# A change to a kernel

A Trainium2 kernel in raw Bass. Each change is traced through the code before it is run; then its result is given, and at the end why.

## The inputs

From the reference program:

~~~python
kernel_name = 'mk_metaformer_d1_conv_nchw768_r4_2f63f2'
_drawn_inputs = setup_inputs
def setup_inputs(seed: int=0):
    np.random.seed(seed)
    _w = jnp.asarray
    def _rec_inputs():
        import jax
        import jax.numpy as jnp
        _gk = jax.random.key(seed)
        x = -0.0002221 + 1 * jax.random.normal(jax.random.fold_in(_gk, 1), (8, 192, 16, 16), jnp.float32)
        return x
    x = _rec_inputs()
    def _L0_conv_setup():
        import jax, jax.numpy as jnp
        import numpy as np
        K = 7
        PAD = K // 2
        EPS = 1e-12
        def _offsets():
            offs = []
            offs += [(i, i) for i in range(K)]
            offs += [(i, K // 2) for i in range(K)]
            offs += [(i, K - 1 - i) for i in range(K)]
            offs += [(K // 2, i) for i in range(K)]
            return offs
        key = jax.random.key(seed)
        k1, k2, k3 = jax.random.split(key, 3)
        B, C, H, W = (8, 192, 16, 16)
        OUT_C = 192
        feature = jax.random.normal(k1, (B, C, H, W), dtype=jnp.float32)
        conv_w = jax.random.normal(k2, (OUT_C, C + 4 * K), dtype=jnp.float32) * 0.02
        conv_b = jax.random.normal(k3, (OUT_C,), dtype=jnp.float32) * 0.02
        return {'feature': feature, 'conv_w': conv_w, 'conv_b': conv_b}
    _L0_conv_all = _L0_conv_setup()
    _L0_conv_in = {k: v for k, v in _L0_conv_all.items() if k in ('conv_w', 'conv_b')}
    del _L0_conv_all
    def _L0_ffn_setup():
        import jax, jax.numpy as jnp
        import numpy as np
        E = 8
        TOP_K = 2
        CAP_RATIO = 1.2
        key = jax.random.key(seed)
        k1, k2, k3, k4 = jax.random.split(key, 4)
        B, L, D, H = (2, 512, 192, 512)
        x = jax.random.normal(k1, (B, L, D), dtype=jnp.float32)
        Wg = jax.random.normal(k2, (D, E), dtype=jnp.float32) * 0.02
        W1 = jax.random.normal(k3, (E, D, 2 * H), dtype=jnp.float32) * 0.02
        W2 = jax.random.normal(k4, (E, H, D), dtype=jnp.float32) * 0.02
        return {'x': x, 'Wg': Wg, 'W1': W1, 'W2': W2}
    _L0_ffn_all = _L0_ffn_setup()
    _L0_ffn_in = {k: v for k, v in _L0_ffn_all.items() if k in ('Wg', 'W1', 'W2')}
    del _L0_ffn_all
    return {'x': x, 'L0_conv_conv_w': _L0_conv_in['conv_w'], 'L0_conv_conv_b': _L0_conv_in['conv_b'], 'L0_ffn_Wg': _L0_ffn_in['Wg'], 'L0_ffn_W1': _L0_ffn_in['W1'], 'L0_ffn_W2': _L0_ffn_in['W2']}
def setup_inputs(seed=0):
    import zlib
    import numpy as np
    out = dict(_drawn_inputs(seed))
    spreads = {}
    factors = {'L0_conv_conv_b': 2.894, 'L0_ffn_Wg': 5.361, 'L0_ffn_W1': 4.639, 'L0_ffn_W2': 4.642}
    for name, (base, spread) in spreads.items():
        noise = np.random.default_rng([zlib.crc32(name.encode()), seed]).standard_normal(out[name].shape)
        drawn = base * np.exp(spread * noise) if base else spread * noise
        out[name] = jnp.asarray(drawn.astype(out[name].dtype))
    for name, factor in factors.items():
        out[name] = (out[name] * factor).astype(out[name].dtype)
    return out
~~~

## The kernel

This version passes the check below. Parts that the changes do not touch are left out, as marked.

~~~python
from contextlib import ExitStack
import numpy as np
import concourse.bass as bass
from concourse import mybir
F32 = mybir.dt.float32
F32R = mybir.dt.float32r
BF16 = mybir.dt.bfloat16
U32 = mybir.dt.uint32
I32 = mybir.dt.int32
ALU = mybir.AluOpType
ACT = mybir.ActivationFunctionType
AX_X = mybir.AxisListType.X
P = 128
IMAGES, C, SIDE = 8, 192, 16
PIXELS = SIDE * SIDE
TOKENS = IMAGES * PIXELS
CB = C - P
TILES = 4
GROUP = TILES * P
GROUPS = TOKENS // GROUP
K = 7
PAD = K // 2
NCORR = 4 * K
REACH = PAD * SIDE + PAD
SPAN = 2 * REACH + 1
SEEN = P + REACH
WIN = P + 2 * REACH
SKEW = WIN + 1
E, TOPK, H = 8, 2, 512
CAP = int(1.2 * TOKENS / E)
CHUNK = CAP + CAP % 2
CHUNKS = [(0, CHUNK), (CHUNK, 2 * CHUNK)]
USED = TOPK * CHUNK
SLOT_TILES = -(-USED // P)
# ... lines 35 to 39 left out
ROW = ROW_B2 + CB
NH = H // P
NW = C + 2 * E
TABLE = E * SLOT_TILES
C_IDENT = 0
C_UPPER = C_IDENT + P
C_IOTA = C_UPPER + P
C_MASK = C_IOTA + P
C_TOK = C_MASK + TILES * NCORR
# ... lines 49 to 83 left out
def metaformer_kernel(nc, x, conv_wt, conv_w, wg, w1, w2, consts, out):
    gram_dram = nc.dram_tensor("gram_dram", [GROUPS, TILES, P * SKEW], F32, kind="Internal").ap()
    rows_dram = nc.dram_tensor("rows_dram", [TOKENS, ROW], F32, kind="Internal").ap()
    with ExitStack() as ctx:
        def sb(name, shape, dt=F32):
            return ctx.enter_context(nc.sbuf_tensor(name, shape, dt))
        def sem(name):
            return ctx.enter_context(nc.semaphore(name))
        bank = [ctx.enter_context(nc.psum_tensor(f"bank{i}", [P, 512], F32)) for i in range(2)]
        low = ctx.enter_context(nc.psum_tensor("low", [P, 1024], F32))
        bank += [low[:, 0:512], low[:, 512:1024]]
        bank.append(ctx.enter_context(nc.psum_tensor("bank4", [P, 512], F32)))
        both = ctx.enter_context(nc.psum_tensor("both", [P, 1024], F32))
        bank += [both[:, 0:512], both[:, 512:1024]]
        bank.append(ctx.enter_context(nc.psum_tensor("bank7", [P, 512], F32)))
        conv_out = [o[:, :].rearrange("p (t n) -> p t n", t=TILES) for o in (both, both, low, both)]
        cst = sb("cst", [P, C_ALL])
        ident = cst[:, C_IDENT:C_IDENT + P]
        iota = cst[:, C_IOTA:C_IOTA + P]
        mask = cst[:, C_MASK:C_TOK].rearrange("p (t n) -> p t n", t=TILES)
# ... lines 104 to 106 left out
        before = sb("before", [P, P], BF16)
# ... lines 108 to 111 left out
        conv_a = sb("conv_a", [P, NW])
        conv_b = sb("conv_b", [CB + NCORR + 1, NW])
# ... lines 114 to 119 left out
        NT = GROUPS * TILES
        xt = sb("xt", [P, NT, C])
        f = pair("f", [P, TILES, C])
        fc = pair("fc", [P, TILES, CB + NCORR + 1])
        ct = sb("ct", [CB + NCORR + 1, GROUP])
        gram = pair("gram", [P, TILES, WIN])
        near = pair("near", [P, TILES, SPAN])
        picked = sb("picked", [P, TILES, NCORR])
# ... lines 128 to 135 left out
        q_a = sb("q_a", [P, NT])
        shift_a = sb("shift_a", [P, NT])
        norm = sb("norm", [P, NT])
        inv_norm = sb("inv_norm", [P, NT])
# ... lines 140 to 151 left out
        seen = sb("seen", [P, GROUPS, TOPK * E], BF16)
# ... lines 153 to 169 left out
        raw_2 = [sb(f"raw_2{b}", [P, NH * C]) for b in range(2)]
        hi_a = [sb(f"hi_a{b}", [P, 2 * H], F32R) for b in range(2)]
        hi_b = [sb(f"hi_b{b}", [P, 2 * H], F32R) for b in range(2)]
        w_2 = [sb(f"w_2{b}", [P, NH, 2, C], F32R) for b in range(2)]
        lo_a = [sb(f"lo_a{b}", [P, 2 * H], F32R) for b in range(2)]
        lo_b = [sb(f"lo_b{b}", [P, 2 * H], F32R) for b in range(2)]
        rows = [sb(f"rows{b}", [P, SLOT_TILES, ROW]) for b in range(2)]
        arg = sb("arg", [P, SLOT_TILES])
        th = sb("th", [P, SLOT_TILES])
# ... lines 179 to 185 stand in the diff
        sil = [sb(f"sil{b}", [P, CHUNK]) for b in range(2)]
        act = [sb(f"act{b}", [P, CHUNK]) for b in range(3)]
        ah = sb("ah", [P, NH, USED], F32R)
        al = sb("al", [P, NH, USED], F32R)
        y_part = pair("y_part", [P, C])
        y = sb("y", [P, SLOT_TILES, C])
        x_in = [sem(f"x_in{g}") for g in range(GROUPS)]
        cst_in = sem("cst_in"); conv_in = sem("conv_in"); gate_in = sem("gate_in")
        w_in = [sem(f"w_in{b}") for b in range(2)]
# ... lines 195 to 200 stand in the diff
        near_in = [sem(f"near_in{b}") for b in range(2)]
        corr_ready = sem("corr_ready"); c_turned = sem("c_turned"); ct_ready = sem("ct_ready")
        conv_done = sem("conv_done"); x1_ready = sem("x1_ready"); x1_out = sem("x1_out")
        var_b = sem("var_b"); sqrt_b = sem("sqrt_b"); tn_ready = sem("tn_ready")
        sums_done = sem("sums_done"); centered = sem("centered"); back_done = sem("back_done"); router_ready = sem("router_ready")
        picked_ready = sem("picked_ready"); spots_ready = sem("spots_ready"); table_done = sem("table_done")
        rows_out = sem("rows_out"); source_ready = sem("source_ready");
        choice_ready = sem("choice_ready"); place_done = sem("place_done"); tn_half = sem("tn_half")
        seen_ready = sem("seen_ready"); shift_ready = sem("shift_ready"); slot_ready = sem("slot_ready")
        w_hi = sem("w_hi"); w_lo = sem("w_lo"); rows_turned = sem("rows_turned")
        x_hi = sem("x_hi"); x_lo = sem("x_lo"); h_done = sem("h_done");
        sil_ready = sem("sil_ready"); act_ready = sem("act_ready")
        a_hi = sem("a_hi"); a_lo = sem("a_lo")
        arg_ready = sem("arg_ready"); th_ready = sem("th_ready"); wt_ready = sem("wt_ready")
        y_done = sem("y_done"); y_half = sem("y_half"); y_ready = sem("y_ready"); added = sem("added")
# ... lines 216 to 218 left out
        def pieces(b):
            r2, w2 = raw_2[b][:, :].rearrange("p (k n) -> p k n", k=NH), w_2[b]
            halves = [slice(0, H), slice(H, 2 * H)]
            return ([(raw_b[b][:, h], hi_b[b][:, h], lo_b[b][:, h]) for h in halves]
                    + [(raw_a[b][:, h], hi_a[b][:, h], lo_a[b][:, h]) for h in halves]
                    + [(r2[:, k, :], w2[:, k, 0, :], w2[:, k, 1, :]) for k in (slice(0, NH // 2), slice(NH // 2, NH))])
        TABLE_AT = TILES * TOPK * E
# ... lines 226 to 232 stand in the diff
            if go == 0:
                return 0, FRONT_TILES, 0, FRONT_TILES * P, bank[7], 0
            return FRONT_TILES, SLOT_TILES, FRONT_TILES * P, USED, bank[6], REST_B
        Y_BANK = [4, 5, 2, 3, 4]
# ... lines 237 to 245 left out
        def _(sp):
            xv = x.rearrange("(t p) c -> p t c", p=P)
            ov = out[0:TOKENS, :].rearrange("(t p) c -> p t c", p=P)
            def load_x(g):
                tiles = slice(g * TILES, (g + 1) * TILES)
                sp.dma_start(xt[:, tiles, :], xv[:, tiles, :]).then_inc(x_in[g], 16)
            load_x(0)
            load_x(1)
            sp.dma_start(cst[:, :], consts).then_inc(cst_in, 16)
# ... lines 255 to 260 left out
            sp.dma_start(conv_a[:, 0:C], conv_wt[0:P, :]).then_inc(conv_in, 16)
            sp.dma_start(conv_b[:, 0:C], conv_wt[P:, :]).then_inc(conv_in, 16)
            def load_weights(e, b):
                w1e = w1[bass.ds(e, 1), :, :].rearrange("e k n -> (e k) n")
                w2e = w2[bass.ds(e, 1), :, :].rearrange("e (k p) n -> (e p) k n", p=P)
                sp.dma_start(raw_b[b][0:CB, :], w1e[P:C, :]).then_inc(w_in[b], 16)
                sp.dma_start(raw_b[b][CB:P, :], w1e[P:C, :]).then_inc(w_in[b], 16)
                sp.dma_start(raw_a[b][:, :], w1e[0:P, :]).then_inc(w_in[b], 16)
                sp.dma_start(raw_2[b][:, :].rearrange("p (k n) -> p k n", k=NH), w2e).then_inc(w_in[b], 16)
            def gram_round(g):
                b, turn = g % 2, g // 2
                for h in range(2):
                    sp.wait_ge(gram_sb, 2 * g + h + 1)
                    sp.dma_start(gram_dram[g, 2 * h:2 * h + 2, 0:P * WIN].rearrange("t (p w) -> p t w", w=WIN),
                                 gram[b][:, 2 * h:2 * h + 2, :]).then_inc(gram_out[h][b], 16)
                if g >= 2:
                    sp.wait_ge(corr_ready, g - 1)
                for h in range(2):
                    sp.wait_ge(gram_out[h][b], 16 * (turn + 1))
                    sp.dma_start(near[b][:, 2 * h:2 * h + 2, :],
                                 gram_dram[g, 2 * h:2 * h + 2, :].rearrange("t (p s) -> p t s", s=SKEW)[:, :, 0:SPAN]
                                 ).then_inc(near_in[b], 16)
            def store_x1(g):
                sp.wait_ge(x1_ready, g + 1)
                tiles = slice(g * TILES, (g + 1) * TILES)
                sp.dma_start(ov[:, tiles, :], xt[:, tiles, :]).then_inc(x1_out, 16)
            def store_rows(g):
                to = rows_dram[g * GROUP:(g + 1) * GROUP, :].rearrange("(t p) r -> p t r", p=P)
                sp.wait_ge(tn_ready, g + 1)
                for h in range(2) if g + 1 == GROUPS else (1,):
                    t = slice(2 * h, 2 * h + 2) if g + 1 == GROUPS else slice(0, TILES)
# ... lines 292 to 303 stand in the diff
            store_rows(2)
            store_rows(3)
            store_x1(3)
            sp.wait_ge(rows_in[1][1], 16 * (SLOT_TILES - FRONT_TILES))
            def expert(e, half, b, first, last):
                if last or first:
                    return
                sp.wait_ge(w_lo, PIECES * e)
                load_weights(e + 1, 1 - b)
            experts(sp, expert)
            sp.wait_ge(x1_out, 16 * GROUPS)
            sp.wait_ge(added, 16 * SLOT_TILES * E)
        @block.gpsimd
        def _(pool):
            G = nc.gpsimd
            G.memset(eps_c[:, :], 1e-6)
            G.memset(eps_t[:, :], 1e-5)
            G.memset(ones[:, :], 1.0)
            G.memset(ones_f[:, :], 1.0)
            G.memset(seen[:, 0, :], 0.0)
            G.memset(conv_b[:, C + E:], 0.0).then_inc(fills, 1)
            for g in range(GROUPS):
                G.memset(ft_b[g], 0.0).then_inc(blank, 1)
            for b in range(2):
                edges = gram[b][:, :, :].rearrange("p t w -> p (t w)")
                for h in range(2):
                    at = 2 * h * WIN
                    G.memset(edges[:, at:at + REACH], 0.0)
# ... lines 332 to 368 stand in the diff
                    pool.wait_ge(rows_turned, 2 * (e - 1))
                    pool.wait_ge(arg_ready, e - 1)
                for t in range(SLOT_TILES):
                    n = e * SLOT_TILES + t
                    G.indirect_dma_start(
                        out=rows[b][:, t, :], out_offset=None, in_=rows_dram,
# ... lines 375 to 380 left out
            pool.wait_ge(x1_out, 16 * GROUPS)
            for e in range(E):
                if e + 2 < E:
                    gather(e + 2)
                for t in range(SLOT_TILES):
# ... lines 386 to 391 left out
                    nc.gpsimd.indirect_dma_start(
                        out=out, out_offset=bass.IndirectOffsetOnAxis(ap=goal[0:m, n:n + 1], axis=0),
                        in_=y[0:m, t, :], in_offset=None, compute_op=ALU.add).then_inc(added, 16)
        @block.scalar
        def _(s):
            def tiles(g):
                return slice(g * TILES, (g + 1) * TILES)
            def deviation(g):
                s.wait_ge(var_a, g + 1)
                nc.scalar.activation(sd_a[:, tiles(g)], mv_a[:, tiles(g), 1], ACT.Sqrt, bias=eps_c[:, :])
                nc.scalar.activation(len_a[:, tiles(g)], mv_a[:, tiles(g), 1], ACT.Sqrt,
                                     scale=float(C)).then_inc(sqrt_a, 1)
            def features(g):
                s.wait_ge(q_ready, g + 1)
# ... lines 406 to 429 stand in the diff
                    at = 2 * h * WIN + REACH
                    nc.scalar.copy(to[:, at:at + 2 * SEEN].rearrange("p (t w) -> p t w", t=2),
                                   bank[2 + h][:, :].rearrange("p (t w) -> p t w", t=2)[:, :, 0:SEEN]).then_inc(gram_sb, 1)
            def take_corr(g):
                s.wait_ge(c_turned, g + 1)
                nc.scalar.copy(ct[:, :], bank[4][0:CB + NCORR + 1, :]).then_inc(ct_ready, 1)
# ... lines 436 to 439 left out
            def normed(g):
                s.wait_ge(shift_ready, g + 1)
                for n in range(g * TILES, (g + 1) * TILES):
                    done = nc.scalar.activation(row[g][:, n - g * TILES, ROW_X:ROW_B2], xt[:, n, :], ACT.Identity,
# ... lines 444 to 446 left out
            def split_hi(half, b, which):
                raw, hi, _ = pieces(b)[which]
                if which == 0:
                    s.wait_ge(w_in[b], W_LOADS * (half + 1))
                nc.scalar.copy(hi, raw).then_inc(w_hi, 1)
            s.wait_ge(fills, 1)
            nc.scalar.activation(warm[:, :], eps_t[:, :], ACT.Sqrt)
# ... lines 454 to 486 stand in the diff
                tile, _, a, z, bank_b, off_b = go_cut(go)
                at = a - tile * P
                nc.scalar.copy(xh_a[:, a:z], bank[6][:, at:at + z - a]).then_inc(x_hi, 1)
                nc.scalar.copy(x_b[:, a:z], bank_b[:, off_b + at:off_b + at + z - a]).then_inc(x_hi, 1)
            slots_hi(0, 0)
            def expert(e, half, b, first, last):
                def hidden_hi(n):
                    c, j = BLOCKS[n]
                    lo, hi = CHUNKS[c]
                    s.wait_ge(act_ready, HT * e + n + 1)
                    nc.scalar.copy(ah[:, j, lo:hi], act[n % 3][:, 0:hi - lo]).then_inc(a_hi, 1)
                for n, (c, j) in enumerate(BLOCKS):
                    lo, hi = CHUNKS[c]
                    s.wait_ge(h_done, HT * e + n + 1)
                    if n >= 2 or not first:
                        s.wait_ge(act_ready, HT * e + n - 1)
                    nc.scalar.activation(sil[n % 2][:, 0:hi - lo], bank[2 * (n % 2) + 1][:, 0:hi - lo],
# ... lines 504 to 506 left out
                    if first and n == 2:
# ... lines 508 to 511 left out
                    if n in HI_AT and not last:
                        if n == 0 and not first:
                            s.wait_ge(y_done, SLOT_TILES * e)
                        split_hi(half if b == 0 else half + 1, 1 - b, HI_AT[n])
# ... lines 516 to 532 left out
                if not last:
                    split_hi(half if b == 0 else half + 1, 1 - b, PIECES - 1)
            experts(s, expert)
        @block.vector
        def _(v):
# ... lines 538 to 544 left out
            def stats(g):
                v.wait_ge(x_in[g], 16)
                for t in range(g * TILES, (g + 1) * TILES):
                    last = V.bn_stats(stat_a[:, t, :], xt[:, t, :])
                then(last)
                for t in range(g * TILES, (g + 1) * TILES):
                    last = V.bn_aggr(mv_a[:, t, :], stat_a[:, t, :])
                last.then_inc(var_a, 1)
            def scales(g):
                n = tiles(g)
                v.wait_ge(sqrt_a, g + 1)
                then(V.scalar_tensor_tensor(out=len_c[:, n], in0=sd_a[:, n], scalar=1e-12, in1=len_a[:, n],
                                            op0=ALU.mult, op1=ALU.max))
# ... lines 558 to 571 stand in the diff
                V.scalar_tensor_tensor(out=conv_b[0:CB, C + E:], in0=bank[4][0:CB, 0:E], scalar=-1.0 / C,
                                       in1=wg_b[:, :], op0=ALU.mult, op1=ALU.add).then_inc(centered, 1)
            def take_router():
                v.wait_ge(back_done, 1)
                V.tensor_copy(conv_a[:, C:C + E], bank[4][:, E:2 * E])
                V.tensor_copy(conv_b[:, C:C + E], bank[4][0:CB + NCORR + 1, 2 * E:3 * E]).then_inc(router_ready, 1)
            def combine(g):
                v.wait_ge(conv_done, g + 1)
                then(V.tensor_tensor(part[:, :, :], conv_out[g][:, :, C + E:NW],
                                     sd_a[:, tiles(g)].unsqueeze(2).broadcast_to([P, TILES, E]), ALU.mult))
                then(V.tensor_tensor(score[:, :, :], conv_out[g][:, :, C:C + E], part[:, :, :], ALU.add))
            def residual(g):
                for t in range(TILES):
                    n = g * TILES + t
                    last = V.scalar_tensor_tensor(out=xt[:, n, :], in0=conv_out[g][:, t, 0:C],
                                                  scalar=norm[:, n:n + 1], in1=xt[:, n, :],
                                                  op0=ALU.mult, op1=ALU.add)
                last.then_inc(x1_ready, 1)
            def stats_b(g):
                v.wait_ge(x1_ready, g + 1)
                for n in range(g * TILES, (g + 1) * TILES):
                    last = V.bn_stats(stat_b[:, n, :], xt[:, n, :])
# ... lines 594 to 597 left out
            def choose(g):
# ... lines 599 to 611 left out
                if g + 1 < GROUPS:
# ... lines 613 to 615 left out
                    V.tensor_tensor(seen[:, g + 1, :], seen[:, g, :], chosen[:, :], ALU.add).then_inc(seen_ready, 1)
            def find_slots(g):
# ... lines 618 to 623 left out
                V.tensor_tensor(slot[:, :], place[:, :], list_at, ALU.add).then_inc(slot_ready, 1)
# ... lines 625 to 629 left out
            def row_scales(g):
                v.wait_ge(sqrt_b, g + 1)
                then(V.reciprocal(rstd_b[:, tiles(g)], sd_b[:, tiles(g)]))
                V.scalar_tensor_tensor(out=shift_b[:, tiles(g)], in0=mv_b[:, tiles(g), 0], scalar=-1.0,
                                       in1=rstd_b[:, tiles(g)], op0=ALU.mult, op1=ALU.mult).then_inc(shift_ready, 1)
                then(V.tensor_tensor(unit[:, :], norm[:, tiles(g)], rstd_b[:, tiles(g)], ALU.mult))
                V.tensor_tensor(row[g][:, :, ROW_DIFF], gap[:, :], unit[:, :], ALU.mult).then_inc(tn_ready, 1)
            def spots(g):
# ... lines 638 to 640 left out
                then(V.tensor_tensor(deep_e[:, :, :], iota[:, 0:SLOT_TILES].unsqueeze(1).broadcast_to([P, n, SLOT_TILES]),
                                     deep[:, :].unsqueeze(2).broadcast_to([P, n, SLOT_TILES]), ALU.is_equal))
                V.tensor_tensor(lane_e[:, :, :], iota.unsqueeze(1).broadcast_to([P, n, P]),
                                lane[:, :].unsqueeze(2).broadcast_to([P, n, P]), ALU.is_equal)
                then(V.tensor_tensor(kept_e[:, :, :], deep_e[:, :, :],
                                     kept[:, :].unsqueeze(2).broadcast_to([P, n, SLOT_TILES]), ALU.mult))
                V.tensor_tensor(tile_e[:, :, :, :],
                                onehot[:, :, :, :].rearrange("p t k e -> p (t k) e").unsqueeze(3).broadcast_to([P, n, E, SLOT_TILES]),
                                kept_e[:, :, :].unsqueeze(2).broadcast_to([P, n, E, SLOT_TILES]),
                                ALU.mult).then_inc(spots_ready, 1)
            def indices():
                used = E * SLOT_TILES
                v.wait_ge(table_done, GROUPS)
                then(V.tensor_reduce(filled[:, :],
                                     bank[7][:, TABLE_AT:TABLE_AT + GROUPS * used].rearrange("p (g n) -> p n g", g=GROUPS),
                                     AX_X, ALU.add))
                V.tensor_scalar(source[:, :], filled[:, :], -1.0, 0.0, ALU.add, ALU.max).then_inc(source_ready, 1)
                then(V.scalar_tensor_tensor(out=vacant[:, :], in0=filled[:, :], scalar=0.0, in1=spare,
                                            op0=ALU.is_equal, op1=ALU.mult))
                V.scalar_tensor_tensor(out=goal[:, :], in0=vacant[:, :], scalar=-1.0, in1=filled[:, :],
# ... lines 661 to 678 stand in the diff
                residual(g)
                stats_b(g)
                if g + 1 < GROUPS:
                    find_slots(g)
                    row_scales(g)
# ... lines 684 to 688 left out
            def slots_lo(e, go):
                tile, _, a, z, bank_b, off_b = go_cut(go)
                at = a - tile * P
                v.wait_ge(x_hi, 4 * e + 2 * go + 1 + go)
                V.tensor_tensor(xl_a[:, a:z], bank[6][:, at:at + z - a], xh_a[:, a:z].bitcast(F32),
                                ALU.subtract).then_inc(x_lo, 1)
                v.wait_ge(x_hi, 4 * e + 2 * go + 2)
                V.tensor_tensor(x_b[CB:P, a:z], bank_b[CB:P, off_b + at:off_b + at + z - a], x_b[CB:P, a:z].bitcast(F32),
                                ALU.subtract).then_inc(x_lo, 1)
            def weights_lo(e, b, which):
# ... lines 699 to 706 stand in the diff
                    c, j = BLOCKS[n]
                    lo, hi = CHUNKS[c]
                    v.wait_ge(a_hi, HT * e + n + 1)
                    V.tensor_tensor(al[:, j, lo:hi], act[n % 3][:, 0:hi - lo], ah[:, j, lo:hi].bitcast(F32),
                                    ALU.subtract).then_inc(a_lo, 1)
                for n, (c, j) in enumerate(BLOCKS):
                    lo, hi = CHUNKS[c]
                    if n >= 3 or not first:
                        v.wait_ge(a_lo, HT * e + n - 2)
                    v.wait_ge(sil_ready, HT * e + n + 1)
                    V.tensor_tensor(act[n % 3][:, 0:hi - lo], bank[2 * (n % 2)][:, 0:hi - lo],
                                    sil[n % 2][:, 0:hi - lo], ALU.mult).then_inc(act_ready, 1)
                    if n >= 1:
                        hidden_lo(n - 1)
                    if n in LO_AT and not last:
                        weights_lo(e + 1, 1 - b, LO_AT[n])
                    if first and n == 2:
                        slots_lo(0, 1)
                    if n == 2:
                        V.tensor_tensor(arg[:, :], rows[b][:, :, ROW_DIFF], sign, ALU.mult).then_inc(arg_ready, 1)
                    if n == 5:
                        v.wait_ge(th_ready, e + 1)
                        V.tensor_scalar(wt[b][:, :], th[:, :], 0.5, 0.5, ALU.mult, ALU.add).then_inc(wt_ready, 1)
                hidden_lo(HT - 1)
                v.wait_ge(wt_ready, e + 1)
                def take_y(t):
# ... lines 733 to 735 left out
                    V.scalar_tensor_tensor(out=y[0:m, t, :], in0=bank[Y_BANK[t]][0:m, 0:C],
                                           scalar=wt[b][0:m, t:t + 1], in1=y_part[t % 2][0:m, :],
                                           op0=ALU.mult, op1=ALU.add).then_inc(y_ready, 1)
                if not first:
# ... lines 740 to 743 left out
                    return
                slots_lo(e + 1, 0)
                take_y(0)
                take_y(1)
# ... lines 748 to 753 stand in the diff
        def _(pe):
            T = nc.tensor
            BUSY_START, BUSY_END = 20, 24
            def keep_busy(n, idle):
                for _ in range(n):
                    T.matmul(idle[:, :], ones[:, :], ones[:, :].unsqueeze(1).broadcast_to([P, 4, P]),
                             start=True, stop=True)
            def turn_f(g):
                if g >= 1:
                    pe.wait_ge(ft_ready, g)
                if g == 1:
# ... lines 765 to 781 stand in the diff
                    win = slice(start, start + SEEN)
                    T.matmul(o, fa[:, own], fa[:, win], start=True, stop=False)
                    last = T.matmul(o, fb[:, own], fb[:, win], start=False, stop=True)
                    if t % 2:
                        last.then_inc(gram_done, 1)
# ... lines 787 to 811 stand in the diff
                T.matmul(bank[4][:, 0:E], ones_f[:, :], wg_a[:, :], start=True, stop=False)
                T.matmul(bank[4][:, 0:E], ones_f[0:CB, :], wg_b[:, :], start=False, stop=True).then_inc(sums_done, 1)
            def router_back():
                pe.wait_ge(centered, 1)
                for at, rows_of in ((E, slice(0, P)), (2 * E, slice(P, C + NCORR + 1))):
                    o = bank[4][0:rows_of.stop - rows_of.start, at:at + E]
                    T.matmul(o, back_a[:, rows_of], conv_a[:, C + E:], start=True, stop=False)
                    last = T.matmul(o, back_b[:, rows_of], conv_b[0:CB, C + E:], start=False, stop=True)
                last.then_inc(back_done, 1)
            def places(g):
                if g == 0:
                    pe.wait_ge(before_ready, 1)
                pe.wait_ge(choice_ready, g + 1)
                o = bank[7][:, 0:TILES * TOPK * E]
                picks = onehot[:, :, :, :].rearrange("p t k e -> p (t k e)")
                T.matmul(o, before[:, :], picks, start=True, stop=False)
                for d in range(1, TILES):
                    n = d * TOPK * E
                    T.matmul(o[:, n:], ones[:, :], picks[:, 0:TILES * TOPK * E - n], start=False, stop=False,
                             skip_group_check=True)
                if g >= 1:
                    pe.wait_ge(seen_ready, g)
                    pe.wait_ge(slot_ready, g)
                T.matmul(o, ones[:, :], seen[:, g, :].unsqueeze(1).broadcast_to([P, TILES, TOPK * E]),
                         start=False, stop=True).then_inc(place_done, 1)
            def fill_table(g):
                used = E * SLOT_TILES
                pe.wait_ge(spots_ready, g + 1)
                o = bank[7][:, TABLE_AT + g * used:TABLE_AT + (g + 1) * used]
                for n in range(TILES * TOPK):
                    last = T.matmul(o, lane_e[:, n, :], tile_e[:, n, :, :].rearrange("p e j -> p (e j)"),
                                    start=(n == 0), stop=(n == TILES * TOPK - 1))
                last.then_inc(table_done, 1)
            pe.wait_ge(fills, 1)
            keep_busy(BUSY_START, bank[0])
            pe.wait_ge(cst_in, 16)
            turn_f(0)
# ... lines 849 to 873 stand in the diff
            keep_busy(BUSY_END, bank[0])
            def turn_rows(e, half, b, go):
                start, end, _, _, bank_b, off_b = go_cut(go)
                pe.wait_ge(rows_in[b][go], 16 * (end - start) * (half + 1))
                if go == 1:
                    pe.wait_ge(x_lo, 4 * e + 1)
                for t in range(start, end):
                    at = (t - start) * P
                    T.transpose(bank[6][:, at:at + P], rows[b][:, t, ROW_X:ROW_X + P], ident)
                    last = T.transpose(bank_b[:, off_b + at:off_b + at + P], rows[b][:, t, ROW_B:], ident)
                last.then_inc(rows_turned, 1)
            turn_rows(0, 0, 0, 0)
            def expert(e, half, b, first, last):
                pe.wait_ge(w_lo, PIECES * e + W1_PIECES)
                for n, (c, j) in enumerate(BLOCKS):
                    lo, hi = CHUNKS[c]
                    if first and n == 2:
                        turn_rows(0, 0, 0, 1)
                    if n >= 2 or not first:
                        pe.wait_ge(act_ready, HT * e + n - 1)
                    if n == 1 and not first:
                        pe.wait_ge(y_ready, SLOT_TILES * e - 1)
                    for half_h in range(2):
                        o = bank[2 * (n % 2) + half_h][:, 0:hi - lo]
# ... lines 898 to 900 left out
                        T.matmul(o, hi_a[b][:, cols], xh_a[:, lo:hi], start=True, stop=False)
                        T.matmul(o, lo_a[b][:, cols], xh_a[:, lo:hi], start=False, stop=False)
# ... lines 903 to 910 left out
                def out_tile(t):
                    m = min(P, USED - t * P)
                    if t == 0:
                        pe.wait_ge(w_lo, PIECES * (e + 1))
# ... lines 915 to 956 left out
~~~

## The check

Each version is built for the chip and then run in the instruction-level simulator with its race detector on. The run must end, and the outputs must be finite and agree with the reference within bounds. A version can fail by a data race, a semaphore race, a deadlock, NaN or inf, wrong values, a read of memory that it has not written, or a refusal by the build. The simulator fills memory that was never written with NaN and refuses most reads of bytes that still belong to an earlier tile.

## Change 1, to the kernel above

~~~diff
--- before.py
+++ after.py
@@ -179,7 +179,8 @@
         wt = [sb(f"wt{b}", [P, SLOT_TILES]) for b in range(2)]
         ft_a = [sb(f"ft_a{g}", [P, GROUP])[:, :] for g in range(GROUPS)]
         ft_b = [sb(f"ft_b{g}", [P, GROUP])[:, :] for g in range(2)]
-        ft_b += [rows[0][:, :, :].rearrange("p t r -> p (t r)")[:, h * GROUP:(h + 1) * GROUP] for h in range(2)]
+        ft_b.append(rows[0][:, :, :].rearrange("p t r -> p (t r)")[:, 0:GROUP])
+        ft_b.append(rows[1][:, :, :].rearrange("p t r -> p (t r)")[:, 0:GROUP])
         xh_a = sb("xh_a", [P, USED], F32R)
         xl_a = sb("xl_a", [P, USED], F32R)
         x_b = sb("x_b", [P, USED], F32R)
@@ -195,6 +196,7 @@
         rows_in = [[sem(f"rows_in{b}_{go}") for go in range(2)] for b in range(2)]
         fills = sem("fills"); blank = sem("blank"); tail_ready = sem("tail_ready"); before_ready = sem("before_ready"); passed = sem("passed"); v_step = sem("v_step")
         var_a = sem("var_a"); sqrt_a = sem("sqrt_a"); q_ready = sem("q_ready"); norm_ready = sem("norm_ready"); f_ready = sem("f_ready")
+        f_back = sem("f_back"); front_turned = sem("front_turned"); ft_front = sem("ft_front"); tail_front = sem("tail_front")
         fc_copied = sem("fc_copied"); f_turned = sem("f_turned"); ft_ready = sem("ft_ready")
         gram_done = sem("gram_done"); gram_sb = sem("gram_sb")
         gram_out = [[sem(f"gram_out{h}_{b}") for b in range(2)] for h in range(2)]
@@ -226,7 +228,7 @@
         ROW_STORES = 2 * (GROUPS + 1)
         PIECES, W1_PIECES = 6, 4
         HI_AT = {0: 0, 2: 1, 3: 2, 5: 3, 6: 4}
-        LO_AT = {1: 0, 3: 1, 4: 2, 6: 3, 7: 4}
+        LO_AT = {1: 0, 3: 1, 4: 2, 6: 3}
         BLOCKS = [(c, j) for c in range(2) for j in range(NH)]
         REST_B = 2 * P
         def go_cut(go):
@@ -292,12 +294,14 @@
                     sp.wait_ge(tn_half, 2 * g + h + 1)
                     sp.dma_start(to[:, t, 0:ROW_B2], row[g][:, t, :]).then_inc(rows_out, 16)
                     sp.dma_start(to[:, t, ROW_B2:], row[g][:, t, ROW_B:]).then_inc(rows_out, 16)
-            for g in range(GROUPS):
-                gram_round(g)
+            gram_round(0)
+            gram_round(1)
             load_weights(0, 0)
+            gram_round(2)
             store_x1(0)
+            load_weights(1, 1)
             store_rows(0)
-            load_weights(1, 1)
+            gram_round(3)
             store_x1(1)
             store_rows(1)
             store_x1(2)
@@ -332,37 +336,50 @@
                     G.memset(edges[:, at + REACH + 2 * SEEN:at + 2 * WIN], 0.0).then_inc(blank, 1)
             def copy_f(g):
                 pool.wait_ge(f_ready, g + 1)
+                if g < 2:
+                    pool.wait_ge(f_back, g + 1)
                 if g >= 2:
                     pool.wait_ge(c_turned, g - 1)
                 G.tensor_copy(fc[g % 2][:, :, 0:CB], f[g % 2][:, :, P:C]).then_inc(fc_copied, 1)
+            def masked_inverse(g):
+                pool.wait_ge(norm_ready, g + 1)
+                if g >= 1:
+                    pool.wait_ge(corr_ready, g)
+                inv = inv_norm[:, g * TILES:(g + 1) * TILES].unsqueeze(2)
+                G.tensor_tensor(picked[:, :, :], mask, inv.broadcast_to([P, TILES, NCORR]),
+                                ALU.mult).then_inc(picked_ready, 1)
+                if g >= 2:
+                    pool.wait_ge(c_turned, g - 1)
+                G.tensor_copy(fc[g % 2][:, :, CB + NCORR:], inv)
             def correlations(g):
                 b = g % 2
-                if g >= 1:
-                    pool.wait_ge(corr_ready, g)
+                pool.wait_ge(picked_ready, g + 1)
                 pool.wait_ge(near_in[b], 32 * (g // 2 + 1))
                 for n, (start, pitch) in enumerate([(0, SIDE + 1), (PAD, SIDE),
                                                     (2 * PAD, SIDE - 1), (PAD * SIDE, 1)]):
-                    last = G.tensor_tensor(picked[:, :, n * K:(n + 1) * K],
+                    last = G.tensor_tensor(fc[b][:, :, CB + n * K:CB + (n + 1) * K],
                                            near[b][:, :, start:start + (K - 1) * pitch + 1:pitch],
-                                           mask[:, :, n * K:(n + 1) * K], ALU.mult)
-                last.then_inc(picked_ready, 1)
-                pool.wait_ge(norm_ready, g + 1)
-                if g >= 2:
-                    pool.wait_ge(c_turned, g - 1)
-                inv = inv_norm[:, g * TILES:(g + 1) * TILES].unsqueeze(2)
-                G.tensor_copy(fc[b][:, :, CB + NCORR:], inv)
-                pool.wait_ge(picked_ready, g + 1)
-                G.tensor_tensor(fc[b][:, :, CB:CB + NCORR], picked[:, :, :],
-                                inv.broadcast_to([P, TILES, NCORR]), ALU.mult).then_inc(corr_ready, 1)
+                                           picked[:, :, n * K:(n + 1) * K], ALU.mult)
+                last.then_inc(corr_ready, 1)
+            def weights_lo(which):
+                raw, hi, lo = pieces(0)[which]
+                pool.wait_ge(w_hi, which + 1)
+                G.tensor_tensor(lo, raw, hi.bitcast(F32), ALU.subtract).then_inc(w_lo, 1)
             copy_f(0)
+            pool.wait_ge(cst_in, 16)
+            masked_inverse(0)
             copy_f(1)
-            pool.wait_ge(cst_in, 16)
             correlations(0)
+            masked_inverse(1)
             copy_f(2)
             correlations(1)
+            masked_inverse(2)
             copy_f(3)
             correlations(2)
+            masked_inverse(3)
             correlations(3)
+            for n in range(PIECES):
+                weights_lo(n)
             def gather(e):
                 b = e % 2
                 if e >= 2:
@@ -406,24 +423,27 @@
                 if g >= 2:
                     s.wait_ge(f_turned, g - 1)
                     s.wait_ge(fc_copied, g - 1)
-                for t in range(TILES):
+                for t in range(2 if g < 2 else TILES):
                     n = g * TILES + t
                     last = nc.scalar.activation(f[g % 2][:, t, :], xt[:, n, :], ACT.Identity,
                                                 bias=shift_a[:, n:n + 1], scale=q_a[:, n:n + 1])
                 last.then_inc(f_ready, 1)
             def take_features(g):
+                if g == 0:
+                    s.wait_ge(front_turned, 1)
+                    nc.scalar.copy(ft_a[g][:, 0:2 * P], bank[0][:, 0:2 * P]).then_inc(ft_front, 1)
+                    s.wait_ge(f_turned, 1)
+                    nc.scalar.copy(ft_a[g][:, 2 * P:], bank[5][:, 0:2 * P]).then_inc(ft_ready, 1)
+                    return
                 s.wait_ge(f_turned, g + 1)
-                if g == 0:
-                    nc.scalar.copy(ft_a[g], bank[0][:, :]).then_inc(ft_ready, 1)
-                    return
                 s.wait_ge(blank, g + 1)
                 nc.scalar.copy(ft_a[g], bank[0][:, :])
                 nc.scalar.copy(ft_b[g][0:CB, :], bank[1][0:CB, :]).then_inc(ft_ready, 1)
-            def take_gram(g):
+            def take_gram(g, halves=(0, 1)):
                 to = gram[g % 2][:, :, :].rearrange("p t w -> p (t w)")
-                if g == 0:
-                    s.wait_ge(blank, 2 * GROUPS)
-                for h in range(2):
+                for h in halves:
+                    if g == 0 and h == 0:
+                        s.wait_ge(blank, 2 * GROUPS)
                     if g >= 2:
                         s.wait_ge(gram_out[h][g % 2], 16 * (g // 2))
                     s.wait_ge(gram_done, 2 * g + h + 1)
@@ -454,33 +474,37 @@
             deviation(0)
             features(0)
             take_features(0)
+            take_gram(0, (0,))
             deviation(1)
+            take_gram(0, (1,))
             features(1)
+            take_features(1)
             deviation(2)
-            take_gram(0)
-            take_features(1)
+            take_gram(1, (0,))
             features(2)
+            take_gram(1, (1,))
             deviation(3)
-            take_gram(1)
+            take_corr(0)
+            features(3)
             take_features(2)
-            features(3)
-            take_corr(0)
             take_gram(2)
             take_corr(1)
             deviation_b(0)
             normed(0)
             take_features(3)
             take_gram(3)
+            take_corr(2)
             deviation_b(1)
-            take_corr(2)
             normed(1)
+            for n in range(PIECES // 2):
+                split_hi(0, 0, n)
+            take_corr(3)
             deviation_b(2)
-            take_corr(3)
             normed(2)
+            for n in range(PIECES // 2, PIECES):
+                split_hi(0, 0, n)
             deviation_b(3)
             normed(3)
-            for n in range(PIECES):
-                split_hi(0, 0, n)
             nc.scalar.activation(warm[:, :], eps_t[:, :], ACT.Silu)
             def slots_hi(e, go):
                 s.wait_ge(rows_turned, 2 * e + go + 1)
@@ -558,14 +582,24 @@
                 then(V.reciprocal(q_a[:, n], len_c[:, n]))
                 V.scalar_tensor_tensor(out=shift_a[:, n], in0=mv_a[:, n, 0], scalar=-1.0, in1=q_a[:, n],
                                        op0=ALU.mult, op1=ALU.mult).then_inc(q_ready, 1)
+                if g < 2:
+                    v.wait_ge(q_ready, g + 1)
+                    for t in range(2, TILES):
+                        at = g * TILES + t
+                        last = V.tensor_scalar(f[g][:, t, :], xt[:, at, :], q_a[:, at:at + 1], shift_a[:, at:at + 1],
+                                               ALU.mult, ALU.add)
+                    last.then_inc(f_back, 1)
                 V.tensor_tensor(inv_norm[:, n], q_a[:, n], sd_a[:, n], ALU.mult).then_inc(norm_ready, 1)
                 then(V.reciprocal(rstd_a[:, n], sd_a[:, n]))
                 then(V.tensor_tensor(norm[:, n], len_c[:, n], rstd_a[:, n], ALU.mult))
             def take_tail():
                 v.wait_ge(blank, 1)
+                v.wait_ge(front_turned, 1)
+                V.tensor_copy(ft_b[0][0:CB, 0:2 * P], bank[1][0:CB, 0:2 * P]).then_inc(tail_front, 1)
                 v.wait_ge(f_turned, 1)
-                V.tensor_copy(ft_b[0][0:CB, :], bank[1][0:CB, :]).then_inc(tail_ready, 1)
+                V.tensor_copy(ft_b[0][0:CB, 2 * P:], bank[6][0:CB, 0:2 * P]).then_inc(tail_ready, 1)
             def center():
+                v.wait_ge(fills, 1)
                 v.wait_ge(sums_done, 1)
                 V.scalar_tensor_tensor(out=conv_a[:, C + E:], in0=bank[4][:, 0:E], scalar=-1.0 / C, in1=wg_a[:, :],
                                        op0=ALU.mult, op1=ALU.add)
@@ -661,18 +695,17 @@
                                        op0=ALU.add, op1=ALU.add).then_inc(source_ready, 1)
             stats(0)
             scales(0)
-            v.wait_ge(fills, 1)
+            take_tail()
+            stats(1)
+            scales(1)
+            center()
+            stats(2)
+            scales(2)
+            take_router()
+            stats(3)
+            scales(3)
             v.wait_ge(cst_in, 16)
             V.tensor_copy(before[:, :], cst[:, C_UPPER:C_UPPER + P]).then_inc(before_ready, 1)
-            stats(1)
-            take_tail()
-            scales(1)
-            stats(2)
-            scales(2)
-            center()
-            stats(3)
-            scales(3)
-            take_router()
             for g in range(GROUPS):
                 combine(g)
                 choose(g)
@@ -699,8 +732,6 @@
                 raw, hi, lo = pieces(b)[which]
                 v.wait_ge(w_hi, PIECES * e + which + 1)
                 V.tensor_tensor(lo, raw, hi.bitcast(F32), ALU.subtract).then_inc(w_lo, 1)
-            for n in range(PIECES):
-                weights_lo(0, 0, n)
             slots_lo(0, 0)
             def expert(e, half, b, first, last):
                 def hidden_lo(n):
@@ -748,6 +779,7 @@
                 slots_lo(e + 1, 1)
                 for t in range(2, SLOT_TILES):
                     take_y(t)
+                weights_lo(e + 1, 1 - b, PIECES - 2)
                 weights_lo(e + 1, 1 - b, PIECES - 1)
             experts(v, expert)
         @block.tensor
@@ -765,17 +797,26 @@
                     pe.wait_ge(tail_ready, 1)
                 pe.wait_ge(f_ready, g + 1)
                 for t in range(TILES):
-                    T.transpose(bank[0][:, t * P:(t + 1) * P], f[g % 2][:, t, 0:P], ident)
-                    last = T.transpose(bank[1][0:CB, t * P:(t + 1) * P], f[g % 2][:, t, P:C], ident)
+                    if t == 2 and g < 2:
+                        pe.wait_ge(f_back, g + 1)
+                    to_a, to_b, at = (bank[5], bank[6], t - 2) if g == 0 and t >= 2 else (bank[0], bank[1], t)
+                    T.transpose(to_a[:, at * P:(at + 1) * P], f[g % 2][:, t, 0:P], ident)
+                    last = T.transpose(to_b[0:CB, at * P:(at + 1) * P], f[g % 2][:, t, P:C], ident)
+                    if t == 1 and g == 0:
+                        last.then_inc(front_turned, 1)
                 last.then_inc(f_turned, 1)
             def grams(g):
-                pe.wait_ge(ft_ready, g + 1)
-                if g == 0:
-                    pe.wait_ge(tail_ready, 1)
                 if g >= 1:
+                    pe.wait_ge(ft_ready, g + 1)
                     pe.wait_ge(gram_sb, 2 * g)
                 fa, fb = ft_a[g], ft_b[g]
                 for t in range(TILES):
+                    if g == 0 and t == 0:
+                        pe.wait_ge(ft_front, 1)
+                        pe.wait_ge(tail_front, 1)
+                    if g == 0 and t == 2:
+                        pe.wait_ge(ft_ready, 1)
+                        pe.wait_ge(tail_ready, 1)
                     o = bank[2 + t // 2][:, 256 * (t % 2):256 * (t % 2) + SEEN]
                     own = slice(t * P, (t + 1) * P)
                     start = t // 2 * PIXELS + t % 2 * (P - REACH)
@@ -787,25 +828,27 @@
             def turn_corr(g):
                 if g >= 1:
                     pe.wait_ge(ct_ready, g)
-                else:
-                    pe.wait_ge(router_ready, 1)
                 pe.wait_ge(fc_copied, g + 1)
                 pe.wait_ge(corr_ready, g + 1)
                 for t in range(TILES):
                     last = T.transpose(bank[4][0:CB + NCORR + 1, t * P:(t + 1) * P], fc[g % 2][:, t, :], ident)
                 last.then_inc(c_turned, 1)
-            def conv(g):
+            def conv_features(g):
                 if g == 0:
                     pe.wait_ge(conv_in, 32)
+                    pe.wait_ge(router_ready, 1)
                 if g in (1, 3):
                     pe.wait_ge(x1_ready, {1: 1, 3: 2}[g])
                 if g == 2:
                     pe.wait_ge(gram_sb, 2 * GROUPS)
+                for t in range(TILES):
+                    T.matmul(conv_out[g][:, t, 0:NW], ft_a[g][:, t * P:(t + 1) * P], conv_a[:, :],
+                             start=True, stop=False, skip_group_check=True)
+            def conv_rest(g):
                 pe.wait_ge(ct_ready, g + 1)
                 for t in range(TILES):
-                    o = conv_out[g][:, t, 0:NW]
-                    T.matmul(o, ft_a[g][:, t * P:(t + 1) * P], conv_a[:, :], start=True, stop=False)
-                    last = T.matmul(o, ct[:, t * P:(t + 1) * P], conv_b[:, :], start=False, stop=True)
+                    last = T.matmul(conv_out[g][:, t, 0:NW], ct[:, t * P:(t + 1) * P], conv_b[:, :],
+                                    start=False, stop=True, skip_group_check=True)
                 last.then_inc(conv_done, 1)
             def router_sums():
                 pe.wait_ge(gate_in, 64)
@@ -849,25 +892,29 @@
             grams(0)
             router_sums()
             turn_f(1)
+            router_back()
             grams(1)
-            router_back()
+            conv_features(0)
+            turn_corr(0)
+            conv_rest(0)
             turn_f(2)
-            turn_corr(0)
-            conv(0)
+            places(0)
             grams(2)
-            places(0)
             turn_corr(1)
-            conv(1)
+            conv_features(1)
+            conv_rest(1)
             turn_f(3)
+            fill_table(0)
             grams(3)
-            fill_table(0)
             places(1)
             turn_corr(2)
-            conv(2)
+            conv_features(2)
+            conv_rest(2)
             fill_table(1)
             places(2)
             turn_corr(3)
-            conv(3)
+            conv_features(3)
+            conv_rest(3)
             fill_table(2)
             places(3)
             fill_table(3)
~~~

### Trace

1. Hunks in order. (a) `ft_b[3]` moves from the second half of `rows[0]` to `rows[1]`. (b) New semaphores `f_back`, `front_turned`, `ft_front`, `tail_front`. (c) `LO_AT` drops `7: 4`. (d) SP order: `load_weights` and `store_x1(0)`/`store_rows(0)` are interleaved with the gram rounds. (e) Pool: `masked_inverse` writes `picked` and the last column of `fc`; `correlations` writes `fc` directly; Pool takes expert 0's `weights_lo`. (f) ACT: half of `features` for g<2, split `take_features(0)`, `take_gram` by halves, `split_hi` earlier. (g) Vector: the back tiles of `f`, a split `take_tail`, reordering, weights pieces 4 and 5 at the end. (h) PE: group 0's back transposes go to banks 5 and 6; `conv` is split into `conv_features` and `conv_rest`, with `skip_group_check=True`; reordering.

2. Does `rows[1]` hold `ft_b[3]`? CAP = int(1.2·2048/8) = 307, CHUNK = 308, USED = 616, SLOT_TILES = 5. ROW exceeds C = 192, so a row buffer has over 960 columns, and 512 fit. The gathers that overwrite it need indices from `indices()`, which waits `table_done` for all 4 groups; PE reaches `fill_table(3)` after `grams(3)`. The gather's own waits are partly left out, but the data dependence is long.

3. Group 0's front and back. ACT produces f tiles 0 and 1, then `f_ready`; Vector produces 2 and 3, then `f_back`. PE waits `f_ready` 1, writes columns 0..255 of banks 0 and 1, increments `front_turned`, waits `f_back` 1, then writes banks 5 and 6. ACT reads bank 0 and bank 5, Vector reads bank 1 and bank 6, each after the matching semaphore. No bank is written by PE while another engine reads it. `grams(0)` at t=0 reads columns 0..178 and at t=1 columns 77..255, all in the front; at t=2 it waits `ft_ready` and `tail_ready`. `turn_f(1)` rewrites banks 0 and 1 only after both of those. Closed.

4. Vector's new `tensor_scalar` takes two fp32 `[P,1]` scalars. `q_a` precedes through `then`, and `v.wait_ge(q_ready, g + 1)` closes the read of `shift_a`. For g=2 the buffer f[0] is rewritten after `f_turned` 1 and `fc_copied` 1; `copy_f` waits both `f_ready` and `f_back`.

5. Pool. `masked_inverse(1)` waits `corr_ready` 1, so `picked` is free; for g=2 the column of `fc[0]` waits `c_turned` 1. `correlations(g)` waits `picked_ready` g+1 and `near_in` 32 * (g // 2 + 1). The inverse column precedes `corr_ready` on the same engine and the same partitions, and each core serves its own 16 partitions in turn. It closes.

6. Deadlock? PE: `router_sums`, `turn_f(1)` (f_ready 2, f_back 2, ft_ready 1), `router_back` (`centered`). Vector reaches `center()` after `scales(1)`, whose needs are `sqrt_a` 2 from ACT `deviation(1)`, which follows `take_gram(0,(0,))`, needing `gram_done` 1 only. Then `conv_features(0)` waits `router_ready` 1, from Vector after `scales(2)`; `sqrt_a` 3 comes from `deviation(2)`, after `take_features(1)`, whose `f_turned` 2 was already given. `turn_corr(0)` writes bank 4 after that same `router_ready`, by PE order.

7. Middle trip: SP holds `gram_round(3)` behind `store_rows(0)`, which needs `tn_ready` 1. That needs ACT `deviation_b(0)`, after `take_gram(2)` and `take_corr(1)`, and Vector `find_slots(0)`, which needs `places(0)` on PE. PE does `places(0)` after `turn_f(2)`, then `grams(2)` and `turn_corr(1)`; none needs gram round 3. `fill_table(0)` before `grams(3)` needs only group 0's spots. The last trip, `conv_features(3)`, waits `x1_ready` 2, given long before. No cycle.

8. `w_lo` now has two incrementers: Pool for the first six, Vector for expert 1 on. Can Vector's first increment meet PE's `PIECES * (e + 1)` = 6 in `out_tile(0)`? Vector gets there at expert 0, n=1, after hidden blocks that need rows gathered by Pool. Pool issues `gather(0)` after its six `weights_lo`, so there is a program-order path, though issue is not completion and the gather's waits are partly left out. A possible semaphore race remains, but it is weak.

9. Now the split convolution. `conv_out[g]` views 1024 columns as 4 tiles of 256: tiles 0 and 1 share one 2 KiB bank, tiles 2 and 3 the next. Formerly each tile ran `start=True` and its `start=False` partner back to back. Now `conv_features` runs four `start=True` matmuls, and only afterwards `conv_rest` runs four `start=False` ones. Does tile 0's partial survive?

10. The Trainium skill's PSUM page says that a `first_mm` matmul clears the written bits of the whole 2 KiB bank over the quadrants it writes, not just its own columns, and that a matmul without it overwrites where the bit is clear. Trip by trip: t=0 sets the bits on columns 0..NW-1 (NW = 208) of the first bank. t=1 with `start=True` clears that bank and sets 256..463. t=2 sets 0..207 of the second bank; t=3 clears these and sets 256..463.

11. `conv_rest`: t=0 with `start=False` meets clear bits on 0..207 and overwrites: the 128-channel product `ft_a · conv_a` is lost. t=1 adds correctly. t=2 loses its product as well, t=3 adds. No later matmul restores them. `skip_group_check=True` lifts the group check on the open groups, so no refusal is expected from that.

12. Consequence: in every group, tiles 0 and 2 keep only the contribution of channels 128..191, correlations and bias. `residual` adds this to `xt` for half of the tokens, and router scores for them also lack 128 channels. All numbers stay finite. `places` also uses `start=False` after one `start=True`, but opens only one group per region there, so it is unaffected.

13. Weighing: the bit clearing happens on every schedule and spoils half the tokens by large amounts. The `w_lo` sharing in step 8 is only possible, with an ordering path through Pool. The forecast is finite output that disagrees with the reference.

Verdict before the run: it gives wrong values (chance of passing: 4 in 100).

### Result

The version failed with a semaphore race.

~~~text
SemaphoreRace: DVE (I-1470) increments semaphore 164:w_lo from 6 to 7 and is not ordered after SP (I-2916)'s wait for it >= 6, which can be met by Pool (I-271) (incremented it to 5), Pool (I-273) (incremented it to 6) and also by Pool (I-271) (incremented it to 5) and this update: on hardware the wait may pass after either.
~~~

## Trying a fix

Step 8 found it: DVE's 6-to-7 increment of `w_lo` is unordered after Pool's sixth. The wait reported is SP's `PIECES * e` at e=1. Vector must wait for 6 before its first increment, which covers every waiter. Steps 10 and 11 hold too on the lost products: here each convolution bank needs one `start=True`.

~~~diff
--- before.py
+++ after.py
@@ -733,4 +733,5 @@
                 v.wait_ge(w_hi, PIECES * e + which + 1)
                 V.tensor_tensor(lo, raw, hi.bitcast(F32), ALU.subtract).then_inc(w_lo, 1)
+            v.wait_ge(w_lo, PIECES)
             slots_lo(0, 0)
             def expert(e, half, b, first, last):
@@ -844,5 +845,5 @@
                 for t in range(TILES):
                     T.matmul(conv_out[g][:, t, 0:NW], ft_a[g][:, t * P:(t + 1) * P], conv_a[:, :],
-                             start=True, stop=False, skip_group_check=True)
+                             start=(t % 2 == 0), stop=False, skip_group_check=True)
             def conv_rest(g):
                 pe.wait_ge(ct_ready, g + 1)
~~~

Every Vector increment of `w_lo` now follows Pool's six. Pool needs only `w_hi` 6, given before ACT's slot copies, so the wait adds no cycle. In each convolution bank the even tile clears the bits, the odd tile overwrites its clear columns, and `conv_rest` adds to both. What remains is a fault in the reordered schedule or a left-out line that the first message hid. Chance of passing: 80 in 100.

The patched version passed the check.

The run confirms that the patched version passes; it was not run on a chip. The wait cures the race and keeps Pool's share of the work. It holds `slots_lo(0, 0)` too; just before expert 1's first `weights_lo` would do. "Vector must wait for 6" is too strong: another semaphore, raised by Pool after its own wait for 6, would serve. "Pool needs only `w_hi` 6" omits its waits in `correlations(3)`. The `start=(t % 2 == 0)` hunk was not tested alone.

## Why change 1 failed

For a wait for at least a count, an increment outside that count is safe when it is ordered after the wait, or after the increments that the wait counted. Vector's first `w_lo` increment had neither order.

Its own `v.wait_ge(w_hi, PIECES * e + which + 1)` counts ScalarE copies, not Pool's subtractions. PE's `pe.wait_ge(w_lo, PIECES * e + W1_PIECES)` passes at 4, so the path to Vector through `h_done` and `sil_ready` proves four of Pool's increments.

Before change 1, the printed `w_lo` increments were all Vector's, in its program order, so none could run ahead of an earlier one.

On a chip, an early pass could let `load_weights(2, 0)` overwrite `raw_2` under Pool's last subtraction. That window is likely narrow, since `gather(0)` likely comes after Pool's six; its call is not printed.

The trace in hindsight. Step 8 found the two incrementers, then called the race "weak". It tested PE's wait for 6 in `out_tile(0)` and not SP's `sp.wait_ge(w_lo, PIECES * e)`. It leaned on the rows gathered after Pool's six subtractions, while conceding that issue is not completion. The printed waits already left the fifth and sixth unproven.

Step 13 then ranked wrong values first as certain on every schedule. A missing order is a property that the detector can report during the run, before outputs are compared.

Steps 9 to 12 stand by the Trainium skill's PSUM page, but the race stopped the version before its outputs were compared. Step 6's "needing `gram_done` 1 only" leaves out the `blank` wait in `take_gram(0, (0,))`; Pool's opening memsets meet it, so it adds no cycle.

To carry over. When a change gives part of one semaphore's increments to a second engine, check for every wait on it for at least a count, on every engine, that each increment which the wait does not count is ordered after that wait or after the increments that the wait counts. A path that proves only some of them, such as 4 of 6 here, does not close it.
